# A change to a kernel

A Trainium2 kernel in Tile. Each change is traced through the code before it is run; then its result is given, and at the end why.

## The inputs

From the reference program:

~~~python
kernel_name = 'mk_adj_resnorm_d2_adj_1024_38a92d'
def setup_inputs(seed: int = 0):
    np.random.seed(seed)
    _w = jnp.asarray
    def _rec_inputs():
        import jax
        import jax.numpy as jnp
        _gk = jax.random.key(seed)
        x = -0.0003929 + 0.9999 * jax.random.normal(jax.random.fold_in(_gk, 1), (32, 512, 1024), jnp.float32)
        _w = (1.0 + jnp.arange(512, dtype=jnp.float32)) ** -0.5
        _w = _w / _w.mean()
        _pij = jnp.clip(0.0625 * _w[:, None] * _w[None, :], 0.0, 1.0)
        _a = jax.random.uniform(jax.random.fold_in(_gk, 2), (512, 512)) < _pij
        _a = jnp.logical_or(_a, jnp.swapaxes(_a, -1, -2))
        _a = jnp.logical_or(_a, jnp.eye(512, dtype=bool))
        _af = _a.astype(jnp.float32)
        _af = _af * jax.random.uniform(jax.random.fold_in(_gk, 3), (512, 512), jnp.float32, 0.05, 0.198159)
        adj = _af
        return x, adj
    x, adj = _rec_inputs()
    def _L0_gnn_setup():
        import jax, jax.numpy as jnp
        import numpy as np
        NEG_SLOPE = 0.01
        key = jax.random.key(seed)
        k1, k2, k3, k4, k5 = jax.random.split(key, 5)
        B, C, N, O = (32, 512, 1024, 512)
        x = jax.random.normal(k1, (B, C, N), dtype=jnp.float32)
        wq = jax.random.normal(k2, (C,), dtype=jnp.float32) * (1.0 / np.sqrt(C))
        wk = jax.random.normal(k3, (C,), dtype=jnp.float32) * (1.0 / np.sqrt(C))
        wm = jax.random.normal(k4, (O, C), dtype=jnp.float32) * (1.0 / np.sqrt(C))
        bm = jax.random.normal(k5, (O,), dtype=jnp.float32) * 0.01
        return {'x': x, 'wq': wq, 'wk': wk, 'wm': wm, 'bm': bm}
    _L0_gnn_all = _L0_gnn_setup()
    _L0_gnn_in = {k: v for k, v in _L0_gnn_all.items() if k in ('wq', 'wk', 'bm', )}
    del _L0_gnn_all
    def _L1_gnn_setup():
        import jax, jax.numpy as jnp
        import numpy as np
        DIM = 199
        K_HOP = 3
        def _khop_support(n, k):
            A = np.eye(n, dtype=np.float64)
            idx = np.arange(n)
            A[idx, (idx + 1) % n] = 1.0
            A[(idx + 1) % n, idx] = 1.0
            S = np.linalg.matrix_power(A, k)
            return (S > 0).astype(np.float32)
        key = jax.random.key(seed)
        kx, kk = jax.random.split(key)
        batch, n, f = (256, DIM, 1024)
        x = jax.random.normal(kx, (batch, n, f), dtype=jnp.float32)
        support = jnp.asarray(_khop_support(n, K_HOP))
        limit = float(np.sqrt(6.0 / (n + n)))
        kernel = jax.random.uniform(kk, (n, n), minval=-limit, maxval=limit, dtype=jnp.float32)
        bias = jnp.zeros((f,), dtype=jnp.float32)
        return {'x': x, 'support': support, 'kernel': kernel, 'bias': bias}
    _L1_gnn_all = _L1_gnn_setup()
    _L1_gnn_in = {k: v for k, v in _L1_gnn_all.items() if k in ('bias', )}
    del _L1_gnn_all
    return {
        "x": x,
        "adj": adj,
        "L0_gnn_wq": _L0_gnn_in["wq"],
        "L0_gnn_wk": _L0_gnn_in["wk"],
        "L0_gnn_bm": _L0_gnn_in["bm"],
        "L1_gnn_bias": _L1_gnn_in["bias"],
    }
~~~

## The kernel

This version passes the check below.

~~~python
from contextlib import ExitStack
import concourse.bass as bass
import concourse.tile as tile
from concourse import mybir
from concourse.masks import make_identity
from concourse._compat import with_exitstack
F32 = mybir.dt.float32
AF = mybir.ActivationFunctionType
ALU = mybir.AluOpType
AX = mybir.AxisListType
NEG_SLOPE = 0.01
EPS = 1e-5
@with_exitstack
def gat_gcn_resnorm_kernel(
    ctx: ExitStack,
    tc: tile.TileContext,
    x: bass.AP,
    adj: bass.AP,
    wq: bass.AP,
    wk: bass.AP,
    bm: bass.AP,
    bias: bass.AP,
    out: bass.AP,
):
    nc = tc.nc
    P = 128
    B, C, N = x.shape
    CT = C // P
    NT = N // P
    H = 512
    NH = N // H
    CE = C // 2 + 1
    const = ctx.enter_context(tc.tile_pool(name="const", bufs=1))
    xpool = ctx.enter_context(tc.tile_pool(name="xpool", bufs=9))
    zpool = ctx.enter_context(tc.tile_pool(name="zpool", bufs=9))
    ppool = ctx.enter_context(tc.tile_pool(name="ppool", bufs=1))
    kpool = ctx.enter_context(tc.tile_pool(name="kpool", bufs=1))
    ypool = ctx.enter_context(tc.tile_pool(name="ypool", bufs=5))
    wpool = ctx.enter_context(tc.tile_pool(name="wpool", bufs=3))
    dpool = ctx.enter_context(tc.tile_pool(name="dpool", bufs=1))
    small = ctx.enter_context(tc.tile_pool(name="small", bufs=4))
    ps_mm = ctx.enter_context(tc.tile_pool(name="ps_mm", bufs=3, space=bass.MemoryType.PSUM))
    ps_s = ctx.enter_context(tc.tile_pool(name="ps_s", bufs=2, space=bass.MemoryType.PSUM))
    ident = const.tile([P, P], F32, name="ident")
    make_identity(nc, ident)
    ones = const.tile([P, P], F32, name="ones")
    nc.vector.memset(ones, 1.0)
    mhalf = const.tile([P, 1], F32, name="mhalf")
    nc.vector.memset(mhalf, -0.5)
    adj_sb = const.tile([P, CT, C], F32, name="adj_sb")
    nc.sync.dma_start(out=adj_sb, in_=adj.rearrange("(r p) c -> p r c", p=P))
    wq_sb = const.tile([P, CT], F32, name="wq_sb")
    nc.scalar.dma_start(out=wq_sb, in_=wq.rearrange("(t p) -> p t", p=P))
    wk_sb = const.tile([P, CT], F32, name="wk_sb")
    nc.scalar.dma_start(out=wk_sb, in_=wk.rearrange("(t p) -> p t", p=P))
    bm_sb = const.tile([P, CT], F32, name="bm_sb")
    nc.scalar.dma_start(out=bm_sb, in_=bm.rearrange("(t p) -> p t", p=P))
    bias_bc = const.tile([P, N], F32, name="bias_bc")
    nc.scalar.dma_start(out=bias_bc, in_=bias.partition_broadcast(P))
    xs = {}
    def load(b):
        xs[b] = []
        for ct in range(CT):
            xt = xpool.tile([P, N], F32, name=f"x_{b}_{ct}", tag="x")
            nc.sync.dma_start(out=xt, in_=x[b, ct * P : (ct + 1) * P, :])
            xs[b].append(xt)
    load(0)
    load(1)
    wmT = const.tile([P, CT, 2 * CE], F32, name="wmT")
    for ct in range(CT):
        pt = ps_s.tile([P, C], F32, name=f"pt_{ct}", tag="s")
        for ot in range(CT):
            nc.tensor.transpose(
                pt[:, ot * P : (ot + 1) * P], adj_sb[:, ot, ct * P : (ct + 1) * P], ident
            )
        nc.vector.tensor_copy(wmT[:, ct, 0:C], pt)
    nc.vector.tensor_copy(wmT[:, :, C], wq_sb)
    nc.vector.tensor_copy(wmT[:, :, C + 1], wk_sb)
    w1 = const.tile([P, CT, C], F32, name="w1")
    nc.vector.tensor_tensor(w1, adj_sb, adj_sb, ALU.mult)
    zs = {}
    ps = {}
    rinvs = {}
    qks = {}
    ys = {}
    ybs = {}
    def project(b):
        xb = xs[b]
        qk = small.tile([P, 2, NT], F32, name=f"qk_{b}", tag="qk")
        zb = []
        for nt in range(NT):
            zp = ps_mm.tile([P, 2, H], F32, name=f"zp_{b}_{nt}", tag="mm")
            for ct in range(CT):
                for h in range(2):
                    nc.tensor.matmul(
                        zp[:, h, 0:CE],
                        xb[ct][:, nt * P : (nt + 1) * P],
                        wmT[:, ct, h * CE : (h + 1) * CE],
                        start=(ct == 0),
                        stop=(ct == CT - 1),
                    )
            zt = zpool.tile([P, 2, CE], F32, name=f"z_{b}_{nt}", tag="z")
            nc.scalar.copy(zt, zp[:, :, 0:CE])
            nc.vector.tensor_copy(qk[:, :, nt], zt[:, 1, CE - 2 : CE])
            zb.append(zt)
        zs[b] = zb
        qks[b] = qk
    def spread(b):
        qk = qks[b]
        qm = small.tile([P, 1], F32, name=f"qm_{b}", tag="qm")
        nc.vector.tensor_reduce(qm, qk[:, 0, :], AX.X, ALU.max)
        qmb = ps_s.tile([P, P], F32, name=f"qmb_{b}", tag="s")
        nc.tensor.matmul(qmb, qm.to_broadcast([P, P]), ident, start=True, stop=True)
        qmax = small.tile([P, 1], F32, name=f"qmax_{b}", tag="qmax")
        nc.vector.tensor_reduce(qmax, qmb, AX.X, ALU.max)
        kp = ps_mm.tile([P, N], F32, name=f"kp_{b}", tag="mm")
        for nt in range(NT):
            nc.tensor.matmul(
                kp[:, nt * P : (nt + 1) * P],
                qk[:, 1, nt : nt + 1].to_broadcast([P, P]),
                ident,
                start=True,
                stop=True,
            )
        return qmax, kp
    def attend(b, qmax, kp):
        q = qks.pop(b)[:, 0, :]
        qc = small.tile([P, NT], F32, name=f"qc_{b}", tag="qc")
        nc.vector.tensor_scalar(qc, q, qmax, None, ALU.subtract)
        k1 = kpool.tile([P, N], F32, name=f"k1_{b}", tag="k1")
        k2 = kpool.tile([P, N], F32, name=f"k2_{b}", tag="k2")
        nc.vector.tensor_scalar(k1, kp, qmax, 0.0, ALU.add, ALU.min)
        nc.vector.tensor_scalar(k2, kp, qmax, 0.0, ALU.add, ALU.max)
        q1 = small.tile([P, NT], F32, name=f"q1_{b}", tag="q1")
        q2 = small.tile([P, NT], F32, name=f"q2_{b}", tag="q2")
        nc.scalar.activation(q1, qc, AF.Exp)
        nc.scalar.activation(q2, qc, AF.Exp, scale=NEG_SLOPE)
        nc.scalar.activation(k1, k1, AF.Exp, scale=1.0 - NEG_SLOPE)
        nc.scalar.activation(k2, k2, AF.Exp, scale=NEG_SLOPE - 1.0)
        pb = ppool.tile([P, NT, N], F32, name=f"p_{b}", tag="p")
        for nt in range(NT):
            nc.scalar.activation(pb[:, nt, :], k1, AF.Copy, scale=q1[:, nt : nt + 1])
            nc.vector.scalar_tensor_tensor(
                pb[:, nt, :], k2, q2[:, nt : nt + 1], pb[:, nt, :], ALU.mult, ALU.max
            )
        dsum = dpool.tile([P, N], F32, name=f"ds_{b}", tag="ds")
        nc.vector.tensor_reduce(dsum, pb.rearrange("p t m -> p m t"), AX.X, ALU.add)
        ps[b] = pb
        rinvs[b] = dsum
    def denominators(b):
        dp = ps_mm.tile([P, N], F32, name=f"dp_{b}", tag="mm")
        for h in range(NH):
            nc.tensor.matmul(
                dp[:, h * H : (h + 1) * H],
                ones,
                rinvs[b][:, h * H : (h + 1) * H],
                start=True,
                stop=True,
            )
        rinv = dpool.tile([P, N], F32, name=f"ri_{b}", tag="ri")
        nc.vector.reciprocal(rinv, dp)
        return rinv
    def layernorm(dst, t, who):
        st = small.tile([P, NH, 6], F32, name=f"st_{who}", tag="st")
        for h in range(NH):
            nc.vector.bn_stats(st[:, h, :], t[:, h * H : (h + 1) * H])
        mv = small.tile([P, 2], F32, name=f"mv_{who}", tag="mv")
        nc.vector.bn_aggr(mv, st)
        rs = small.tile([P, 1], F32, name=f"rs_{who}", tag="rs")
        nc.gpsimd.tensor_scalar(rs, mv[:, 1:2], EPS, None, ALU.add)
        nc.gpsimd.tensor_tensor(rs, rs, mhalf, ALU.pow)
        nb = small.tile([P, 1], F32, name=f"nb_{who}", tag="nb")
        nc.vector.scalar_tensor_tensor(nb, mv[:, 0:1], -1.0, rs, ALU.mult, ALU.mult)
        nc.scalar.activation(dst, t, AF.Identity, bias=nb, scale=rs)
    def layer0(b):
        zb, pb, xb = zs.pop(b), ps.pop(b), xs.pop(b)
        ys[b], ybs[b] = [], []
        for ot in range(CT):
            op = ps_mm.tile([P, N], F32, name=f"op_{b}_{ot}", tag="mm")
            for nt in range(NT):
                for h in range(NH):
                    nc.tensor.matmul(
                        op[:, h * H : (h + 1) * H],
                        zb[nt].rearrange("p a c -> p (a c)")[:, ot * P : (ot + 1) * P],
                        pb[:, nt, h * H : (h + 1) * H],
                        start=(nt == 0),
                        stop=(nt == NT - 1),
                    )
            if ot == 0:
                rinv = denominators(b)
            t = wpool.tile([P, N], F32, name=f"t_{b}_{ot}", tag="t")
            nc.vector.tensor_tensor(t, op, rinv, ALU.mult)
            nc.scalar.activation(t, t, AF.Relu, bias=bm_sb[:, ot : ot + 1])
            nc.vector.tensor_tensor(t, t, xb[ot], ALU.add)
            y = ypool.tile([P, N], F32, name=f"y_{b}_{ot}", tag="y")
            layernorm(y, t, f"0_{b}_{ot}")
            yb = ypool.tile([P, N], F32, name=f"yb_{b}_{ot}", tag="yb")
            nc.gpsimd.tensor_tensor(yb, y, bias_bc, ALU.add)
            ys[b].append(y)
            ybs[b].append(yb)
    def layer1(b, between):
        yt, yb = ys.pop(b), ybs.pop(b)
        for mt in range(CT):
            op = ps_mm.tile([P, N], F32, name=f"o1_{b}_{mt}", tag="mm")
            for ct in range(CT):
                for h in range(NH):
                    nc.tensor.matmul(
                        op[:, h * H : (h + 1) * H],
                        w1[:, ct, mt * P : (mt + 1) * P],
                        yt[ct][:, h * H : (h + 1) * H],
                        start=(ct == 0),
                        stop=(ct == CT - 1),
                    )
            if mt == 0 and between is not None:
                got = spread(between)
            t = wpool.tile([P, N], F32, name=f"u_{b}_{mt}", tag="t")
            nc.vector.tensor_tensor(t, op, yb[mt], ALU.add)
            o = wpool.tile([P, N], F32, name=f"o_{b}_{mt}", tag="o")
            layernorm(o, t, f"1_{b}_{mt}")
            nc.sync.dma_start(out=out[b, mt * P : (mt + 1) * P, :], in_=o)
            if mt == 0 and between is not None:
                attend(between, *got)
    project(0)
    attend(0, *spread(0))
    for b in range(B):
        layer0(b)
        if b + 2 < B:
            load(b + 2)
        if b + 1 < B:
            project(b + 1)
        layer1(b, b + 1 if b + 1 < B else None)
_INS = ["x", "adj", "L0_gnn_wq", "L0_gnn_wk", "L0_gnn_bm", "L1_gnn_bias"]
_OUTS = [((32, 512, 1024), "float32")]
def kernel(**inputs):
    import numpy as _np
    import concourse.bacc as _bacc
    import concourse.tile as _tile
    from concourse import mybir as _mybir
    from concourse.bass_utils import run_bass_kernel_spmd as _run
    nc = _bacc.Bacc("TRN2", target_bir_lowering=False, num_devices=1)
    arrays, args = {}, []
    for name in _INS:
        a = _np.ascontiguousarray(inputs[name])
        arrays[f"in_{name}_dram"] = a
        args.append(nc.dram_tensor(f"in_{name}_dram", a.shape, _mybir.dt.from_np(a.dtype), kind="ExternalInput").ap())
    for i, (shape, dtype) in enumerate(_OUTS):
        dt = _mybir.dt.from_np(_np.dtype(dtype))
        args.append(nc.dram_tensor(f"out_{i}_dram", shape, dt, kind="ExternalOutput").ap())
    with _tile.TileContext(nc) as tc:
        gat_gcn_resnorm_kernel(tc, *args)
    r = _run(nc, [arrays], core_ids=[0])
    got = tuple(r.results[0][f"out_{i}_dram"] for i in range(len(_OUTS)))
    return got[0]
~~~

## The check

Each version is built for the chip and then run in the instruction-level simulator with its race detector on. The run must end, and the outputs must be finite and agree with the reference within bounds. A version can fail by a data race, a semaphore race, a deadlock, NaN or inf, wrong values, a read of memory that it has not written, or a refusal by the build. The simulator fills memory that was never written with NaN and refuses most reads of bytes that still belong to an earlier tile. Tile gives a tile its slot at its first write; tiles of one tag take their slots in the order in which the code first writes them, while other ready work may be reordered; a deadlock over slots is found when the kernel is built.

## Change 1, to the kernel above

~~~diff
--- before.py
+++ after.py
@@ -5,11 +5,15 @@
 from concourse.masks import make_identity
 from concourse._compat import with_exitstack
 F32 = mybir.dt.float32
+BF16 = mybir.dt.bfloat16
+U32 = mybir.dt.uint32
 AF = mybir.ActivationFunctionType
 ALU = mybir.AluOpType
 AX = mybir.AxisListType
 NEG_SLOPE = 0.01
 EPS = 1e-5
+TINY = 2.0**-126
+FAR = -1e30
 @with_exitstack
 def gat_gcn_resnorm_kernel(
     ctx: ExitStack,
@@ -30,17 +34,23 @@
     H = 512
     NH = N // H
     CE = C // 2 + 1
+    ZW = C + 2
+    TW = 2 * C + 2
+    R = P - 2
+    NB = N // R + 1
+    LAST = N - (NB - 1) * R
     const = ctx.enter_context(tc.tile_pool(name="const", bufs=1))
-    xpool = ctx.enter_context(tc.tile_pool(name="xpool", bufs=9))
-    zpool = ctx.enter_context(tc.tile_pool(name="zpool", bufs=9))
-    ppool = ctx.enter_context(tc.tile_pool(name="ppool", bufs=1))
-    kpool = ctx.enter_context(tc.tile_pool(name="kpool", bufs=1))
+    xpool = ctx.enter_context(tc.tile_pool(name="xpool", bufs=12))
+    tpool = ctx.enter_context(tc.tile_pool(name="tpool", bufs=6))
+    gpool = ctx.enter_context(tc.tile_pool(name="gpool", bufs=4))
+    upool = ctx.enter_context(tc.tile_pool(name="upool", bufs=8))
     ypool = ctx.enter_context(tc.tile_pool(name="ypool", bufs=5))
-    wpool = ctx.enter_context(tc.tile_pool(name="wpool", bufs=3))
-    dpool = ctx.enter_context(tc.tile_pool(name="dpool", bufs=1))
+    wpool = ctx.enter_context(tc.tile_pool(name="wpool", bufs=5))
+    junk = ctx.enter_context(tc.tile_pool(name="junk", bufs=1))
     small = ctx.enter_context(tc.tile_pool(name="small", bufs=4))
     ps_mm = ctx.enter_context(tc.tile_pool(name="ps_mm", bufs=3, space=bass.MemoryType.PSUM))
     ps_s = ctx.enter_context(tc.tile_pool(name="ps_s", bufs=2, space=bass.MemoryType.PSUM))
+    dram = ctx.enter_context(tc.tile_pool(name="dram", bufs=2, space=bass.MemoryType.DRAM))
     ident = const.tile([P, P], F32, name="ident")
     make_identity(nc, ident)
     ones = const.tile([P, P], F32, name="ones")
@@ -57,6 +67,58 @@
     nc.scalar.dma_start(out=bm_sb, in_=bm.rearrange("(t p) -> p t", p=P))
     bias_bc = const.tile([P, N], F32, name="bias_bc")
     nc.scalar.dma_start(out=bias_bc, in_=bias.partition_broadcast(P))
+    tri = const.tile([P, 2, P], F32, name="tri")
+    nc.vector.memset(tri, 1.0)
+    nc.gpsimd.affine_select(
+        out=tri[:, 0, :], in_=tri[:, 0, :], pattern=[[-1, P]], compare_op=ALU.is_ge,
+        fill=0.0, base=0, channel_multiplier=1,
+    )
+    nc.vector.memset(tri[0:1, 0, :], 1.0)
+    nc.gpsimd.affine_select(
+        out=tri[:, 1, :], in_=tri[:, 1, :], pattern=[[1, P]], compare_op=ALU.is_ge,
+        fill=0.0, base=-1, channel_multiplier=-1,
+    )
+    nc.gpsimd.affine_select(
+        out=tri[:, 1, :], in_=tri[:, 1, :], pattern=[[0, P]], compare_op=ALU.is_ge,
+        fill=1.0, base=P - 2, channel_multiplier=-1,
+    )
+    el = const.tile([P, 2], F32, name="el")
+    nc.vector.memset(el, 1.0)
+    nc.vector.memset(el[0:1, :], 0.0)
+    nc.gpsimd.affine_select(
+        out=el, in_=el, pattern=[[0, 2]], compare_op=ALU.is_ge,
+        fill=0.0, base=P - 2, channel_multiplier=-1,
+    )
+    nc.vector.tensor_scalar(el[:, 1:2], el[:, 1:2], NEG_SLOPE, None, ALU.mult)
+    nel = const.tile([P, 2], F32, name="nel")
+    nc.vector.tensor_scalar(nel, el, -1.0, None, ALU.mult)
+    cel = const.tile([P, 2], F32, name="cel")
+    nc.vector.memset(cel, 0.0)
+    nc.vector.memset(cel[0:1, 1:2], FAR)
+    nc.gpsimd.affine_select(
+        out=cel[:, 0:1], in_=cel[:, 0:1], pattern=[[0, 1]], compare_op=ALU.is_ge,
+        fill=FAR, base=P - 2, channel_multiplier=-1,
+    )
+    later = const.tile([P, 2, NB, NB], F32, name="later")
+    nc.vector.memset(later, 1.0)
+    nc.gpsimd.affine_select(
+        out=later[:, 0], in_=later[:, 0], pattern=[[-1, NB], [1, NB]], compare_op=ALU.is_ge,
+        fill=0.0, base=-1, channel_multiplier=0,
+    )
+    nc.gpsimd.affine_select(
+        out=later[:, 1], in_=later[:, 1], pattern=[[1, NB], [-1, NB]], compare_op=ALU.is_ge,
+        fill=0.0, base=-1, channel_multiplier=0,
+    )
+    first = const.tile([P, 2 * N - P], F32, name="first")
+    nc.vector.memset(first, TINY)
+    nc.gpsimd.affine_select(
+        out=first, in_=first, pattern=[[-1, 2 * N - P]], compare_op=ALU.is_ge,
+        fill=0.0, base=N - P - 1, channel_multiplier=1,
+    )
+    zrow = const.tile([P, NT, ZW], F32, name="zrow")
+    zs = const.tile([P, NB, ZW], F32, name="zs")
+    nc.vector.memset(zs, 0.0)
+    nc.vector.memset(zs[:, :, C : C + 1], FAR)
     xs = {}
     def load(b):
         xs[b] = []
@@ -66,7 +128,7 @@
             xs[b].append(xt)
     load(0)
     load(1)
-    wmT = const.tile([P, CT, 2 * CE], F32, name="wmT")
+    wmT = const.tile([P, CT, ZW], F32, name="wmT")
     for ct in range(CT):
         pt = ps_s.tile([P, C], F32, name=f"pt_{ct}", tag="s")
         for ot in range(CT):
@@ -76,90 +138,152 @@
         nc.vector.tensor_copy(wmT[:, ct, 0:C], pt)
     nc.vector.tensor_copy(wmT[:, :, C], wq_sb)
     nc.vector.tensor_copy(wmT[:, :, C + 1], wk_sb)
-    w1 = const.tile([P, CT, C], F32, name="w1")
+    w1 = adj_sb
     nc.vector.tensor_tensor(w1, adj_sb, adj_sb, ALU.mult)
-    zs = {}
-    ps = {}
-    rinvs = {}
-    qks = {}
+    info = {}
     ys = {}
-    ybs = {}
-    def project(b):
+    def project(b, nt):
         xb = xs[b]
-        qk = small.tile([P, 2, NT], F32, name=f"qk_{b}", tag="qk")
-        zb = []
-        for nt in range(NT):
-            zp = ps_mm.tile([P, 2, H], F32, name=f"zp_{b}_{nt}", tag="mm")
-            for ct in range(CT):
-                for h in range(2):
-                    nc.tensor.matmul(
-                        zp[:, h, 0:CE],
-                        xb[ct][:, nt * P : (nt + 1) * P],
-                        wmT[:, ct, h * CE : (h + 1) * CE],
-                        start=(ct == 0),
-                        stop=(ct == CT - 1),
-                    )
-            zt = zpool.tile([P, 2, CE], F32, name=f"z_{b}_{nt}", tag="z")
-            nc.scalar.copy(zt, zp[:, :, 0:CE])
-            nc.vector.tensor_copy(qk[:, :, nt], zt[:, 1, CE - 2 : CE])
-            zb.append(zt)
-        zs[b] = zb
-        qks[b] = qk
-    def spread(b):
-        qk = qks[b]
-        qm = small.tile([P, 1], F32, name=f"qm_{b}", tag="qm")
-        nc.vector.tensor_reduce(qm, qk[:, 0, :], AX.X, ALU.max)
-        qmb = ps_s.tile([P, P], F32, name=f"qmb_{b}", tag="s")
-        nc.tensor.matmul(qmb, qm.to_broadcast([P, P]), ident, start=True, stop=True)
-        qmax = small.tile([P, 1], F32, name=f"qmax_{b}", tag="qmax")
-        nc.vector.tensor_reduce(qmax, qmb, AX.X, ALU.max)
-        kp = ps_mm.tile([P, N], F32, name=f"kp_{b}", tag="mm")
+        zp = ps_mm.tile([P, 2, H], F32, name=f"zp_{b}_{nt}", tag="mm")
+        for ct in range(CT):
+            for h in range(2):
+                nc.tensor.matmul(
+                    zp[:, h, 0:CE],
+                    xb[ct][:, nt * P : (nt + 1) * P],
+                    wmT[:, ct, h * CE : (h + 1) * CE],
+                    start=(ct == 0),
+                    stop=(ct == CT - 1),
+                )
+        nc.scalar.copy(zrow[:, nt, :].rearrange("p (h c) -> p h c", h=2), zp[:, :, 0:CE])
+    def order(b):
+        qb = ps_mm.tile([P, N], F32, name=f"qb_{b}", tag="mm")
         for nt in range(NT):
             nc.tensor.matmul(
-                kp[:, nt * P : (nt + 1) * P],
-                qk[:, 1, nt : nt + 1].to_broadcast([P, P]),
+                qb[:, nt * P : (nt + 1) * P],
+                zrow[:, nt, C : C + 1].to_broadcast([P, P]),
                 ident,
                 start=True,
                 stop=True,
             )
-        return qmax, kp
-    def attend(b, qmax, kp):
-        q = qks.pop(b)[:, 0, :]
-        qc = small.tile([P, NT], F32, name=f"qc_{b}", tag="qc")
-        nc.vector.tensor_scalar(qc, q, qmax, None, ALU.subtract)
-        k1 = kpool.tile([P, N], F32, name=f"k1_{b}", tag="k1")
-        k2 = kpool.tile([P, N], F32, name=f"k2_{b}", tag="k2")
-        nc.vector.tensor_scalar(k1, kp, qmax, 0.0, ALU.add, ALU.min)
-        nc.vector.tensor_scalar(k2, kp, qmax, 0.0, ALU.add, ALU.max)
-        q1 = small.tile([P, NT], F32, name=f"q1_{b}", tag="q1")
-        q2 = small.tile([P, NT], F32, name=f"q2_{b}", tag="q2")
-        nc.scalar.activation(q1, qc, AF.Exp)
-        nc.scalar.activation(q2, qc, AF.Exp, scale=NEG_SLOPE)
-        nc.scalar.activation(k1, k1, AF.Exp, scale=1.0 - NEG_SLOPE)
-        nc.scalar.activation(k2, k2, AF.Exp, scale=NEG_SLOPE - 1.0)
-        pb = ppool.tile([P, NT, N], F32, name=f"p_{b}", tag="p")
+        zd = dram.tile([N, ZW], F32, name=f"zd_{b}", tag="zd")
+        rank = small.tile([P, NT], F32, name=f"rank_{b}", tag="rank")
+        sgn = small.tile([P, NT], F32, name=f"sgn_{b}", tag="sgn")
+        ranki = small.tile([P, NT], U32, name=f"ranki_{b}", tag="ranki")
         for nt in range(NT):
-            nc.scalar.activation(pb[:, nt, :], k1, AF.Copy, scale=q1[:, nt : nt + 1])
+            o = N - P - nt * P
+            lt = junk.tile([P, N], BF16, name=f"lt_{b}_{nt}", tag="lt")
             nc.vector.scalar_tensor_tensor(
-                pb[:, nt, :], k2, q2[:, nt : nt + 1], pb[:, nt, :], ALU.mult, ALU.max
-            )
-        dsum = dpool.tile([P, N], F32, name=f"ds_{b}", tag="ds")
-        nc.vector.tensor_reduce(dsum, pb.rearrange("p t m -> p m t"), AX.X, ALU.add)
-        ps[b] = pb
-        rinvs[b] = dsum
-    def denominators(b):
-        dp = ps_mm.tile([P, N], F32, name=f"dp_{b}", tag="mm")
-        for h in range(NH):
-            nc.tensor.matmul(
-                dp[:, h * H : (h + 1) * H],
-                ones,
-                rinvs[b][:, h * H : (h + 1) * H],
-                start=True,
-                stop=True,
-            )
-        rinv = dpool.tile([P, N], F32, name=f"ri_{b}", tag="ri")
-        nc.vector.reciprocal(rinv, dp)
-        return rinv
+                lt, qb, zrow[:, nt, C : C + 1], first[:, o : o + N],
+                ALU.subtract, ALU.is_lt, accum_out=rank[:, nt : nt + 1],
+            )
+            nc.vector.tensor_copy(ranki[:, nt : nt + 1], rank[:, nt : nt + 1])
+            sc = nc.gpsimd.indirect_dma_start(
+                out=zd[:, :],
+                out_offset=bass.IndirectOffsetOnAxis(ap=ranki[:, nt : nt + 1], axis=0),
+                in_=zrow[:, nt, :],
+                in_offset=None,
+                bounds_check=N - 1,
+                oob_is_err=False,
+            )
+            tc.declare_no_dep(sc.ins, group=f"sc_{b}", reason="ranks are distinct")
+            tc.add_to_no_dep_group(f"sc_{b}", sc.ins)
+            sg = junk.tile([P, N], BF16, name=f"sg_{b}_{nt}", tag="sg")
+            nc.scalar.activation(
+                sg, qb, AF.Sign, bias=zrow[:, nt, C + 1 : C + 2], accum_out=sgn[:, nt : nt + 1]
+            )
+        qmax = small.tile([P, 1], F32, name=f"qmax_{b}", tag="qmax")
+        nc.vector.tensor_reduce(qmax, qb, AX.X, ALU.max)
+        idx = small.tile([P, NT], U32, name=f"idx_{b}", tag="idx")
+        nc.vector.tensor_scalar(idx, sgn, -0.5, 0.5 * N, ALU.mult, ALU.add)
+        t = small.tile([P, 2, NT], F32, name=f"tk_{b}", tag="tk")
+        nc.vector.tensor_scalar(t[:, 0, :], zrow[:, :, C + 1], qmax, 0.0, ALU.add, ALU.min)
+        nc.vector.tensor_scalar(t[:, 1, :], zrow[:, :, C + 1], qmax, 0.0, ALU.add, ALU.max)
+        a12 = small.tile([P, NT, 2], F32, name=f"a12_{b}", tag="a12")
+        nc.scalar.activation(a12[:, :, 0], t[:, 0, :], AF.Exp, scale=1.0 - NEG_SLOPE)
+        nc.scalar.activation(a12[:, :, 1], t[:, 1, :], AF.Exp, scale=NEG_SLOPE - 1.0)
+        for j in range(NB):
+            n = R if j < NB - 1 else LAST
+            nc.sync.dma_start(
+                out=zs[1 : 1 + n, j, 0 : C + 1], in_=zd[j * R : j * R + n, 0 : C + 1]
+            )
+        bw = small.tile([P, 2], F32, name=f"bw_{b}", tag="bw")
+        nc.vector.scalar_tensor_tensor(bw, nel, qmax, cel, ALU.mult, ALU.add)
+        w = small.tile([P, 2, NB], F32, name=f"w_{b}", tag="w")
+        for i in range(2):
+            nc.scalar.activation(
+                w[:, i, :], zs[:, :, C], AF.Exp, bias=bw[:, i : i + 1], scale=el[:, i : i + 1]
+            )
+        info[b] = (idx, a12, w)
+    def weigh(b):
+        idx, a12, w = info[b]
+        lt = junk.tile([P, 2, NB, P], F32, name=f"lw_{b}", tag="lw")
+        for i in range(2):
+            nc.vector.tensor_tensor(
+                lt[:, i],
+                tri[:, i, :].unsqueeze(1).to_broadcast([P, NB, P]),
+                w[:, i, :].unsqueeze(2).to_broadcast([P, NB, P]),
+                ALU.mult,
+            )
+        we = small.tile([P, 2, NB], F32, name=f"we_{b}", tag="we")
+        nc.vector.tensor_scalar(we, w, el[:, 0:1], None, ALU.mult)
+        wl = small.tile([P, 2, NB, NB], F32, name=f"wl_{b}", tag="wl")
+        for i in range(2):
+            nc.vector.tensor_tensor(
+                wl[:, i], later[:, i], we[:, i, :].unsqueeze(1).to_broadcast([P, NB, NB]), ALU.mult
+            )
+        wc = small.tile([P, 2, NB], F32, name=f"wc_{b}", tag="wc")
+        nc.vector.tensor_reduce(wc, wl, AX.X, ALU.add)
+        dp = ps_s.tile([P, 2, NB], F32, name=f"dp_{b}", tag="s")
+        for i in range(2):
+            nc.tensor.matmul(dp[:, i, :], tri[:, i, :], we[:, i, :], start=True, stop=False)
+            nc.tensor.matmul(dp[:, i, :], ones, wc[:, i, :], start=False, stop=True)
+        d = small.tile([P, NB, 2], F32, name=f"d_{b}", tag="d")
+        nc.vector.tensor_copy(d.rearrange("p j i -> p i j"), dp)
+        td = dram.tile([NB * R, TW], F32, name=f"td_{b}", tag="td")
+        info[b] = (idx, a12, lt, d, td)
+    def table(b, step):
+        idx, a12, lt, d, td = info[b]
+        for i, j in ((0, NB - 1 - step), (1, step)):
+            n = R if j < NB - 1 else LAST + 1
+            tp = ps_s.tile([P, C], F32, name=f"tp_{b}_{i}_{j}", tag="s")
+            nc.tensor.matmul(tp, lt[:, i, j, :], zs[:, j, 0:C], start=True, stop=True)
+            ts = tpool.tile([P, C + 2], F32, name=f"ts_{b}_{i}_{j}", tag=f"ts{i}")
+            nc.scalar.copy(ts[:, 0:C], tp)
+            if i == 0:
+                if j > 0:
+                    nc.sync.dma_start(out=zs[0:1, j - 1, 0:C], in_=ts[0:1, 0:C])
+                nc.sync.dma_start(out=td[j * R : j * R + n, 0:C], in_=ts[1 : 1 + n, 0:C])
+            else:
+                if j < NB - 1:
+                    nc.sync.dma_start(out=zs[P - 1 : P, j + 1, 0:C], in_=ts[P - 1 : P, 0:C])
+                nc.gpsimd.tensor_copy(ts[:, C : C + 2], d[:, j, :])
+                nc.sync.dma_start(out=td[j * R : j * R + n, C:TW], in_=ts[1 : 1 + n, :])
+    def pick(b):
+        idx, a12, lt, d, td = info.pop(b)
+        us = []
+        for mt in range(NT):
+            g = gpool.tile([P, TW], F32, name=f"g_{b}_{mt}", tag="g")
+            nc.gpsimd.indirect_dma_start(
+                out=g,
+                out_offset=None,
+                in_=td[:, :],
+                in_offset=bass.IndirectOffsetOnAxis(ap=idx[:, mt : mt + 1], axis=0),
+                bounds_check=N,
+                oob_is_err=False,
+            )
+            den = small.tile([P, 4], F32, name=f"den_{b}_{mt}", tag="den")
+            nc.vector.scalar_tensor_tensor(
+                den[:, 2:4], g[:, 2 * C : TW], 1.0, a12[:, mt, :], ALU.mult, ALU.mult,
+                accum_out=den[:, 0:1],
+            )
+            nc.vector.reciprocal(den[:, 1:2], den[:, 0:1])
+            ra = small.tile([P, 2], F32, name=f"ra_{b}_{mt}", tag="ra")
+            nc.vector.tensor_scalar(ra, a12[:, mt, :], den[:, 1:2], None, ALU.mult)
+            u = upool.tile([P, C], F32, name=f"u_{b}_{mt}", tag="u")
+            nc.scalar.activation(u, g[:, 0:C], AF.Copy, scale=ra[:, 0:1])
+            nc.vector.scalar_tensor_tensor(u, g[:, C : 2 * C], ra[:, 1:2], u, ALU.mult, ALU.add)
+            us.append(u)
+        info[b] = us
     def layernorm(dst, t, who):
         st = small.tile([P, NH, 6], F32, name=f"st_{who}", tag="st")
         for h in range(NH):
@@ -173,33 +297,22 @@
         nc.vector.scalar_tensor_tensor(nb, mv[:, 0:1], -1.0, rs, ALU.mult, ALU.mult)
         nc.scalar.activation(dst, t, AF.Identity, bias=nb, scale=rs)
     def layer0(b):
-        zb, pb, xb = zs.pop(b), ps.pop(b), xs.pop(b)
-        ys[b], ybs[b] = [], []
+        us, xb = info.pop(b), xs.pop(b)
+        ys[b] = []
         for ot in range(CT):
             op = ps_mm.tile([P, N], F32, name=f"op_{b}_{ot}", tag="mm")
-            for nt in range(NT):
-                for h in range(NH):
-                    nc.tensor.matmul(
-                        op[:, h * H : (h + 1) * H],
-                        zb[nt].rearrange("p a c -> p (a c)")[:, ot * P : (ot + 1) * P],
-                        pb[:, nt, h * H : (h + 1) * H],
-                        start=(nt == 0),
-                        stop=(nt == NT - 1),
-                    )
-            if ot == 0:
-                rinv = denominators(b)
+            for mt in range(NT):
+                nc.tensor.transpose(
+                    op[:, mt * P : (mt + 1) * P], us[mt][:, ot * P : (ot + 1) * P], ident
+                )
             t = wpool.tile([P, N], F32, name=f"t_{b}_{ot}", tag="t")
-            nc.vector.tensor_tensor(t, op, rinv, ALU.mult)
-            nc.scalar.activation(t, t, AF.Relu, bias=bm_sb[:, ot : ot + 1])
+            nc.scalar.activation(t, op, AF.Relu, bias=bm_sb[:, ot : ot + 1])
             nc.vector.tensor_tensor(t, t, xb[ot], ALU.add)
             y = ypool.tile([P, N], F32, name=f"y_{b}_{ot}", tag="y")
             layernorm(y, t, f"0_{b}_{ot}")
-            yb = ypool.tile([P, N], F32, name=f"yb_{b}_{ot}", tag="yb")
-            nc.gpsimd.tensor_tensor(yb, y, bias_bc, ALU.add)
             ys[b].append(y)
-            ybs[b].append(yb)
-    def layer1(b, between):
-        yt, yb = ys.pop(b), ybs.pop(b)
+    def layer1(b):
+        yt = ys.pop(b)
         for mt in range(CT):
             op = ps_mm.tile([P, N], F32, name=f"o1_{b}_{mt}", tag="mm")
             for ct in range(CT):
@@ -211,24 +324,30 @@
                         start=(ct == 0),
                         stop=(ct == CT - 1),
                     )
-            if mt == 0 and between is not None:
-                got = spread(between)
-            t = wpool.tile([P, N], F32, name=f"u_{b}_{mt}", tag="t")
-            nc.vector.tensor_tensor(t, op, yb[mt], ALU.add)
-            o = wpool.tile([P, N], F32, name=f"o_{b}_{mt}", tag="o")
-            layernorm(o, t, f"1_{b}_{mt}")
-            nc.sync.dma_start(out=out[b, mt * P : (mt + 1) * P, :], in_=o)
-            if mt == 0 and between is not None:
-                attend(between, *got)
-    project(0)
-    attend(0, *spread(0))
-    for b in range(B):
-        layer0(b)
-        if b + 2 < B:
-            load(b + 2)
-        if b + 1 < B:
-            project(b + 1)
-        layer1(b, b + 1 if b + 1 < B else None)
+            t = wpool.tile([P, N], F32, name=f"v_{b}_{mt}", tag="t")
+            nc.vector.tensor_tensor(t, op, yt[mt], ALU.add)
+            nc.gpsimd.tensor_tensor(t, t, bias_bc, ALU.add)
+            layernorm(t, t, f"1_{b}_{mt}")
+            nc.sync.dma_start(out=out[b, mt * P : (mt + 1) * P, :], in_=t)
+    for s in range(-2, B):
+        new, mid = s + 2, s + 1
+        if 0 <= s:
+            layer0(s)
+        if new < B and new >= 2:
+            load(new)
+        if 0 <= mid < B:
+            weigh(mid)
+        for step in range(NB):
+            if new < B and step < NT:
+                project(new, step)
+            if 0 <= mid < B:
+                table(mid, step)
+        if 0 <= mid < B:
+            pick(mid)
+        if new < B:
+            order(new)
+        if 0 <= s:
+            layer1(s)
 _INS = ["x", "adj", "L0_gnn_wq", "L0_gnn_wk", "L0_gnn_bm", "L1_gnn_bias"]
 _OUTS = [((32, 512, 1024), "float32")]
 def kernel(**inputs):
~~~

### Trace

**1. Hunks, in order.**
- Constants: BF16, U32, TINY, FAR. ZW=514, TW=1026, R=126, NB=1024//126+1=9, LAST=1024-1008=16.
- Pools: zpool, ppool, kpool, dpool go. tpool (6), gpool (4), upool (8), junk (1) and a DRAM pool (2) come. xpool goes from 9 to 12, wpool from 3 to 5.
- Const tiles: tri, el, nel, cel, later, first, zrow, zs are added.
- `w1 = adj_sb`; wmT becomes [P, CT, ZW], the same 514 columns.
- project writes zrow; order sorts by scatter; weigh builds weights; table makes prefix and suffix sums; pick gathers; layer0 transposes; layer1 works in place.
- The driver becomes a three-stage loop, s from -2 to 31.

**2. Sizes.** PSUM: ps_mm holds 3 tiles of 4096 bytes, which is 6 banks; ps_s holds 2 of 2048 bytes, which is 2 banks. Eight of eight fit. zp, qb, op are tag "mm"; pt, tp, dp are tag "s".

**3. SBUF. Do the larger const tiles and deeper pools fit?** All SBUF pools are entered on `ctx` and live together. A pool takes bufs times the largest tile, per tag, padded to 32 bytes per partition. Const, in bytes per partition:
- ident 512, ones 512, mhalf 32, adj_sb 8192, wq/wk/bm 96, bias_bc 4096: 13440.
- tri 1024, el/nel/cel 96, later 2·81·4=648, padded 672: 1792, running 15232.
- first (2·1024-128)·4=7680, running 22912.
- zrow 8·514·4=16448, running 39360.
- zs 9·514·4=18504, padded 18528, running 57888.
- wmT 4·514·4=8224, running 66112.

The other pools:
- xpool 12·4096=49152, running 115264.
- tpool has two tags, `tag=f"ts{i}"`, each 6·2080 (514·4=2056, padded): 24960, running 140224.
- gpool 4·4128 (1026·4=4104, padded): 16512, running 156736.
- upool 8·2048=16384, running 173120.
- ypool 5·4096=20480, running 193600.
- wpool 5·4096=20480, running 214080.
- junk: lt 2048, sg 2048, lw 2·9·128·4=9216: 13312, running 227392.
- small, 4 bufs: rank, sgn, ranki, qmax, idx 160; tk, a12 128; bw 32; w, we, wc, d 384; wl 672; den, ra 64; st 64; mv, rs, nb 96. That is 1600·4=6400, running 233792.

The Trainium skill's SBUF page gives 224 KiB = 229376 active bytes per partition on trn2, and about 208 KiB = 212992 after the descriptor scratch. The total of 233792 exceeds both: by 20800 bytes against the usable figure and by 4416 against the whole partition.

**4. Does the same counting admit the earlier kernel?** Const 29856, xpool 36864, zpool 9·2080=18720, ppool 32768, kpool 8192, ypool with two tags 40960, wpool with two tags 24576, dpool 8192, small about 1536. The sum is 201664, under 212992. The method agrees with a version that builds. Could padding alone tip the new total? Padding adds only a few hundred bytes outside small, and without small at all the sum is 227392, still 14400 over the usable figure. The large terms alone (const, xpool, tpool, gpool, upool, ypool, wpool) already reach 214080, above 212992. The finding stands: not enough SBUF.

**5. Ranks.** `first` is TINY where 895+p-c >= 0. With c=o+m and o=896-128·nt this gives m < 128·nt+p, so equal q values are split by index. The last slice starts at 0 and the first ends at 896+1024=1920, the tile width. The ranks are distinct, 0 to 1023, inside `bounds_check=N - 1`. The scatters touch disjoint zd rows. How the no-dep group keeps the later reads of zd ordered after all eight scatters is in builder code not printed.

**6. Table arithmetic.** For i=0, tri is 1 where k>=m, and row 0 (carry) is all 1. w on row 0 is exp(0)=1 and on row 127 is exp(FAR)=0. For i=1 it is k<m with row 127 all 1; w is 0 on row 0 and 1 on row 127. First trip: j=8 for i=0, whose carry row `zs[0:1, 8]` stays at the memset zero; j=0 for i=1, whose row 127 also stays zero. Middle trip: step 4, both at j=4, with carries written at step 3. Last trip: step 8, j=0 and j=8, with no carry out. Rows 17 to 126 of block 8 keep FAR in column C, so their weight is 0. Stale carries of another batch are finite and meet weight 0.

td gets rows 0 to 1007 from eight full blocks and 1008 to 1024 from `LAST + 1`=17 rows. idx=512-sgn/2 lies in 0 to 1024, so every gathered row is written. Column order 0:512, 512:1024, 1024:1026 matches the reads in pick.

**7. Denominators.** `later` selects j'>j for i=0 and j'<j for i=1. In dp the i=0 group closes before the i=1 `start=True`. That start clears bits, not data, by the Trainium skill's PSUM page, so the finished columns survive.

**8. Operands.** No GpSimd operand (ts, d, el, tri, t and others) is in PSUM. qb is read by VectorE with `first` in SBUF, one PSUM input. PSUM writes come only from TensorE in fp32. The bfloat16 tiles are junk outputs; the accumulators rank and sgn are fp32. Nothing here is clearly illegal.

**9. Lifetimes.** x of s, s+1, s+2 needs 12 slots, with load(s+2) after layer0(s). Eight u tiles are read by layer0 before pick writes eight more. One lw is written in weigh and read by table in the same stage. The in-place `w1` follows the transposes that read adj_sb, and Tile tracks that. No slot cycle appears.

**10. Weighing.** The algebra, indices and slot order hold up. The open point of step 5 would matter only in a kernel that builds. The space shortage is met first, during the build, on every schedule: 233792 bytes asked of about 212992 usable. The forecast is that the build refuses the kernel for lack of SBUF space.

Verdict before the run: the build refuses it (chance of passing: 4 in 100).

### Result

The version was refused by the build.

~~~text
ValueError: Not enough space for pool "wpool" with 20 kb per partition, max_allocated=0 in MemoryType.SB. There was 18.78125 kb per partition left
  Pool allocated at kernel.py:48
  line 369, in kernel: gat_gcn_resnorm_kernel(tc, *args)
~~~

## Trying a fix

Step 3 found it: `wpool` asks 20 KiB with 18.78125 left, and `junk` and `small` follow. With 193600 bytes allocated, the ceiling is 212832, so 20960 must go. `xpool` needs only eight slots, because `load(new)` follows `layer0(s)`; shallower `tpool` tags supply the rest.

~~~diff
--- before.py
+++ after.py
@@ -41,6 +41,6 @@
     LAST = N - (NB - 1) * R
     const = ctx.enter_context(tc.tile_pool(name="const", bufs=1))
-    xpool = ctx.enter_context(tc.tile_pool(name="xpool", bufs=12))
-    tpool = ctx.enter_context(tc.tile_pool(name="tpool", bufs=6))
+    xpool = ctx.enter_context(tc.tile_pool(name="xpool", bufs=8))
+    tpool = ctx.enter_context(tc.tile_pool(name="tpool", bufs=4))
     gpool = ctx.enter_context(tc.tile_pool(name="gpool", bufs=4))
     upool = ctx.enter_context(tc.tile_pool(name="upool", bufs=8))
~~~

The pools shrink by 16384 and 8320 bytes, from 233792 to 209088, leaving 3744 under the ceiling the message implies. At most two batches of x are live in program order, and each `ts` tile is last read before its tag's fourth successor is first written, so no slot cycle should arise. The remaining risk is a fault hidden until now, above all the no-dependency group on the scatters to `zd` or an accumulator form. Chance of passing: 80 in 100.

The patched version passed the check.

The run confirms that the pools fit at 209088 bytes and that the rest of the change passes the check; the patched version was not run on a chip. The patch cures the fault. It gives up prefetch depth for x, from twelve slots to eight, and staging depth in `tpool`, from six to four slots per tag. The two changed lines were tested only together. `wpool` or `gpool` could have supplied part of the space instead.

## Why change 1 failed

The deciding rule is the pool's space check: every SBUF pool entered on `ctx` stays resident, so the sum over tags of padded tile bytes times `bufs` has to fit in one partition. The check comes from the message; the capacity, about 208 KiB usable of 224 KiB, comes from the Trainium skill's SBUF page. Before the change the pools summed to 201664 bytes, which left room.

On a chip. The build refuses this version, so no program exists and nothing reaches a chip.

The trace in hindsight. Step 3 decided it. Its 193600 bytes before `wpool` and the 19232 reported left give 212832, which lies 160 below the 212992 it took as usable; the printed code does not explain those 160. Its total of 233792 recounts correctly, as does the 201664 of step 4.

Step 9 is false in "x of s, s+1, s+2 needs 12 slots": `layer0(s)` makes the last reads of x[s] before `load(s+2)`, so two batches, 8 slots, are enough, and the patched version passed with 8. Its finding of no slot cycle is unaffected.

Step 5 left the no-dep group open as unprinted builder code. The first build stopped before that could matter; the patched version keeps those scatter lines, so the simulator accepted them there.

To carry over. When a rewrite adds resident tiles and deepens SBUF pools, sum padded tile bytes times bufs per tag, in pool order, against the roughly 208 KiB usable per partition.
